# A change to a kernel

A Trainium2 kernel in raw Bass. Each change is traced through the code before it is run; then its result is given, and at the end why.

## The inputs

From the reference program:

~~~python
kernel_name = 'mk_perceiver_d4_seqx_r4_96a312'
~~~

The reference program's inputs, by name, type and shape:

~~~text
x: float32 [8, 64, 256]
ctx_512: float32 [8, 1601, 128]
L0_xattn_ln1_g: float32 [256]
L0_xattn_ln1_b: float32 [256]
L0_xattn_ln2_g: float32 [256]
L0_xattn_ln2_b: float32 [256]
L0_xattn_a1_wq: float32 [16, 256, 32]
L0_xattn_a1_wk: float32 [16, 256, 32]
L0_xattn_a1_wv: float32 [16, 256, 32]
L0_xattn_a1_li1_w: float32 [512, 256]
L0_xattn_a1_li1_b: float32 [256]
L0_xattn_a1_lnx_g: float32 [256]
L0_xattn_a1_lnx_b: float32 [256]
L0_xattn_a1_lny_g: float32 [256]
L0_xattn_a1_lny_b: float32 [256]
L0_xattn_a1_ln3_g: float32 [256]
L0_xattn_a1_ln3_b: float32 [256]
L0_xattn_a1_li2_w: float32 [256, 1024]
L0_xattn_a1_li2_b: float32 [1024]
L0_xattn_a1_li3_w: float32 [1024, 256]
L0_xattn_a1_li3_b: float32 [256]
L0_xattn_a2_wq: float32 [16, 256, 32]
L0_xattn_a2_wk: float32 [16, 128, 32]
L0_xattn_a2_wv: float32 [16, 128, 32]
L0_xattn_a2_li1_w: float32 [512, 256]
L0_xattn_a2_li1_b: float32 [256]
L0_xattn_a2_lnx_g: float32 [256]
L0_xattn_a2_lnx_b: float32 [256]
L0_xattn_a2_lny_g: float32 [128]
L0_xattn_a2_lny_b: float32 [128]
L0_xattn_a2_ln3_g: float32 [256]
L0_xattn_a2_ln3_b: float32 [256]
L0_xattn_a2_li2_w: float32 [256, 1024]
L0_xattn_a2_li2_b: float32 [1024]
L0_xattn_a2_li3_w: float32 [1024, 256]
L0_xattn_a2_li3_b: float32 [256]
L0_attn_Wqkv: float32 [256, 768]
L0_attn_bqkv: float32 [768]
L0_attn_Wo: float32 [256, 256]
L0_attn_bo: float32 [256]
L0_attn_gamma: float32 [256]
L0_attn_beta: float32 [256]
L0_ffn_Wg: float32 [256, 8]
L0_ffn_W1: float32 [8, 256, 352]
L0_ffn_W2: float32 [8, 256, 352]
L0_ffn_W3: float32 [8, 352, 256]
L0_ffn_Ws1: float32 [256, 704]
L0_ffn_Ws2: float32 [256, 704]
L0_ffn_Ws3: float32 [704, 256]
L1_xattn_Wq: float32 [256, 256]
L1_xattn_bq: float32 [256]
L1_xattn_Wk: float32 [128, 256]
L1_xattn_bk: float32 [256]
L1_xattn_Wv: float32 [128, 256]
L1_xattn_bv: float32 [256]
L1_attn_time_decay: float32 [256]
L1_attn_time_first: float32 [256]
L1_attn_time_mix_k: float32 [256]
L1_attn_time_mix_v: float32 [256]
L1_attn_time_mix_r: float32 [256]
L1_attn_Wk: float32 [256, 256]
L1_attn_Wv: float32 [256, 256]
L1_attn_Wr: float32 [256, 256]
L1_attn_Wo: float32 [256, 256]
L1_ffn_w_router: float32 [256, 8]
L1_ffn_w1: float32 [8, 256, 1024]
L1_ffn_w2: float32 [8, 1024, 256]
L1_ffn_bias: float32 [1, 1, 256]
L2_xattn_Wq: float32 [256, 1024]
L2_xattn_Wk: float32 [128, 1024]
L2_xattn_Wv: float32 [128, 1024]
L2_xattn_Wo: float32 [1024, 256]
L2_xattn_bo: float32 [256]
L2_attn_Wq: float32 [256, 256]
L2_attn_Wk: float32 [256, 256]
L2_attn_Wv: float32 [256, 256]
L2_attn_Wu: float32 [256, 256]
L2_attn_bu: float32 [256]
L2_ffn_gate_w: float32 [8, 256]
L2_ffn_w1: float32 [8, 256, 256]
L2_ffn_b1: float32 [8, 256]
L2_ffn_w2: float32 [8, 256, 256]
L2_ffn_b2: float32 [8, 256]
L2_ffn_w3: float32 [8, 256, 256]
L2_ffn_b3: float32 [8, 256]
L2_ffn_sw1: float32 [256, 256]
L2_ffn_sb1: float32 [256]
L2_ffn_sw2: float32 [256, 256]
L2_ffn_sb2: float32 [256]
L2_ffn_sw3: float32 [256, 256]
L2_ffn_sb3: float32 [256]
L3_xattn_Wq: float32 [256, 256]
L3_xattn_Wkv: float32 [512, 128]
L3_xattn_Wo: float32 [256, 256]
L3_attn_Wq: float32 [256, 256]
L3_attn_bq: float32 [256]
L3_attn_Wk: float32 [256, 256]
L3_attn_bk: float32 [256]
L3_attn_Wv: float32 [256, 256]
L3_attn_bv: float32 [256]
L3_attn_Wd: float32 [256, 256]
L3_attn_bd: float32 [256]
L3_ffn_gate_w: float32 [16, 256]
L3_ffn_w_gate_up: float32 [16, 256, 256]
L3_ffn_w_down: float32 [16, 128, 256]
L3_ffn_shared_w_gate: float32 [704, 256]
L3_ffn_shared_w_up: float32 [704, 256]
L3_ffn_shared_w_down: float32 [256, 704]
L3_ffn_shared_gate_w: float32 [1, 256]
~~~

## The kernel

This version passes the check below. Parts that the changes do not touch are left out, as marked.

~~~python
from collections import namedtuple
from contextlib import ExitStack, contextmanager
import numpy as np
import concourse.bass as bass
from concourse import mybir
ACT = mybir.ActivationFunctionType
ALU = mybir.AluOpType
AX = mybir.AxisListType
F32 = mybir.dt.float32
F32R = mybir.dt.float32r
U32 = mybir.dt.uint32
P = 128
B, S, D = 8, 64, 256
N = B * S
NT = N // P
KC = D // P
KEYS, CD = 1601, 128
KCH = -(-KEYS // P)
KPAD = KCH * P
KEVEN = KEYS + KEYS % 2
# ... lines 21 to 23 left out
BANK = 512
# ... lines 25 to 41 left out
        self.engine, self.sem, self.count = engine, sem, 0
# ... lines 43 to 46 left out
class Weights:
    def __init__(self, region, fields):
        self.region, self.fields = region, fields
    def __call__(self, name, rows=P):
        at, width = self.fields[name]
# ... lines 52 to 61 left out
def perceiver_kernel(nc, dram, packs, out):
    with ExitStack() as stack:
# ... lines 64 to 74 left out
        ident = sb("ident", [P, P])
# ... lines 76 to 88 left out
        ps = stack.enter_context(nc.psum_tensor("ps", [P, 8, BANK], F32))
# ... lines 90 to 105 left out
        with signals(nc, "x_landed", "filled", "made") as (x_landed, filled, made), nc.Block() as block:
# ... lines 107 to 112 left out
            def _(pool):
                pool.memset(ident[:], 0.0).then_inc(filled, 1)
# ... lines 115 to 177 left out
        def dense(products, pool=None, dve=None, act=None, sync=None):
            def nth(n):
                return sum(p[3] == products[n][3] for p in products[:n + 1])
            with signals(nc, "product_ready", "taken_by_scalar", "taken_by_vector") as \
# ... lines 182 to 205 left out
                def _(scalar):
                    for n, (terms, rows, cols, engine, take) in enumerate(products):
                        if engine == "act":
                            scalar.wait_ge(product_ready, n + 1)
                            take(nc.scalar, ps[0:rows, n % 8, 0:cols]).then_inc(taken_by_scalar, 1)
# ... lines 211 to 213 left out
                def _(vector):
                    if dve is not None:
                        dve(vector)
                    for n, (terms, rows, cols, engine, take) in enumerate(products):
                        if engine == "dve":
                            vector.wait_ge(product_ready, n + 1)
                            take(nc.vector, ps[0:rows, n % 8, 0:cols]).then_inc(taken_by_vector, 1)
# ... lines 221 to 253 left out
        def rows_to_norms(products, norms, turned, pool=None):
            per = len(norms)
            with signals(nc, "chain", "product_ready", "var_ready", "std_ready", "z_ready", "turned_ready") as \
# ... lines 257 to 282 left out
                def _(dve):
                    link = Chain(dve, chain)
                    turn = {}
# ... lines 286 to 292 left out
                    def apply(t, n):
                        src, z, add, affine = norms[n]
                        dve.wait_ge(std_ready, turn[t, n])
# ... lines 296 to 303 left out
                    for step in range(NT + per):
                        if step < NT:
                            dve.wait_ge(product_ready, step + 1)
# ... lines 307 to 347 left out
        def values_by_head(src, w, dst, dh, engine="both"):
# ... lines 349 to 356 left out
        def self_attention(qT, kT, v, oT, scale, dh, maskT=None, columns=None):
            PAIRS = H // 2
# ... lines 359 to 361 left out
            with ExitStack() as own, signals(nc, *names) as \
# ... lines 363 to 365 left out
                probs = sb("probs", [P, 2, PAIRS, P], where=own)
# ... lines 367 to 373 left out
                with nc.Block() as block:
                    @block.tensor
                    def _(pe):
                        def scores(t):
                            if t:
                                pe.wait_ge(shifted, t)
                            for i in range(4):
                                for j in range(4):
                                    for half in range(2):
                                        rows = slice(HP * j, HP * j + HP)
                                        at = (2 * t + half) * S
                                        last = pe.matmul(ps[half * S:half * S + S, j, i * S:(i + 1) * S],
                                                         qT[rows, i, at:at + S], kT[rows, i, at:at + S],
                                                         start=True, stop=True)
                            last.then_inc(scores_ready, 1)
                        def turn(t):
                            pe.wait_ge(shifted, t + 1)
                            for g in range(2):
                                if t:
                                    pe.wait_ge(exp_ready, 2 * t - 1 + g)
                                for i in range(4):
                                    pair = 2 * (4 * g + i)
                                    last = pe.transpose(ps[:, 4 + g, i * P:(i + 1) * P],
                                                        less[:, t % 2, pair:pair + 2, :].rearrange("p h k -> p (h k)"),
                                                        ident[:])
                                last.then_inc(turned_ready, 1)
                        def values(t):
# ... lines 401 to 425 left out
                        def turn_out(t):
                            pe.wait_ge(normal_ready, 2 * t + 2)
                            for c in range(chunks):
                                at = (2 + c % 2) * P
# ... lines 430 to 444 left out
                    if maskT is not None:
                        @block.gpsimd
                        def _(pool):
                            for t in range(NT):
                                if t >= 2:
                                    pool.wait_ge(out_ready, t - 1)
                                for g in range(2):
                                    at = slice(4 * g, 4 * g + 4)
# ... lines 453 to 458 left out
                    def _(act):
                        def exponents(t):
                            if t >= 2:
                                act.wait_ge(out_ready, t - 1)
                            for g in range(2):
                                act.wait_ge(turned_ready, 2 * t + g + 1)
                                nc.scalar.activation(probs[:, t % 2, 4 * g:4 * g + 4, :],
                                                     ps[:, 4 + g, :].rearrange("p (n r) -> p n r", r=P),
                                                     ACT.Exp, scale=scale).then_inc(exp_ready, 1)
# ... lines 468 to 485 left out
                    def _(dve):
                        link = Chain(dve, chain)
                        def shift(t):
                            dve.wait_ge(scores_ready, t + 1)
# ... lines 490 to 512 left out
        def three_passes(pe, out, high, low, moving_high, moving_low, start, stop):
            pe.matmul(out, high, moving_high, start=start, stop=False)
            pe.matmul(out, high, moving_low, start=False, stop=False)
            return pe.matmul(out, low, moving_high, start=False, stop=stop)
        PARTS = [range(0, 4), range(4, 8), range(8, 12), range(12, KCH)]
        def keys_in(chunk):
            return P if chunk < KCH - 1 else KLAST
        def one_head_attention(q, term, keysT, keys, landed):
            PAIRS = B // 2
            names = ("chain", "scores_half", "scores_ready", "top_ready", "probs_half", "probs_ready", "turned_ready",
                     "turned_act", "turned_dve", "value_ready", "value_kept", "value_turned", "value_stored")
            with ExitStack() as own, signals(nc, *names) as \
                    (chain, scores_half, scores_ready, top_ready, probs_half, probs_ready, turned_ready,
                     turned_act, turned_dve, value_ready, value_kept, value_turned, value_stored):
                probs = sb("probs", [P, 2, KEYS], where=own)
                probsT = sb("probsT", [P, KCH, P], where=own)
                value = sb("value", [P, 2, CD], where=own)
# ... lines 530 to 533 left out
                flat = ps[:, 0:4, :].rearrange("p n k -> p (n k)")
                half_cols = slice(0, 2 * BANK), slice(2 * BANK, KEYS)
                with nc.Block() as block:
                    @block.tensor
                    def _(pe):
                        def scores(p):
                            pe.wait_ge(landed[p], 64)
                            for n in range(4):
                                if p and n in (0, 2):
                                    pe.wait_ge(probs_ready if n else probs_half, p)
                                w = min(BANK, KEYS - n * BANK)
                                for half in range(2):
                                    rows = slice(half * S, half * S + S)
                                    last = pe.matmul(ps[rows, n, 0:w], q[:, 2 * p * S + half * S:2 * p * S + half * S + S],
                                                     keysT[p][:, half, n * BANK:n * BANK + w], start=True, stop=True)
                                if n == 1:
                                    last.then_inc(scores_half, 1)
                            last.then_inc(scores_ready, 1)
                        def turn_part(p, g):
# ... lines 553 to 555 left out
                            for k, chunk in enumerate(PARTS[g]):
                                w = keys_in(chunk)
                                last = pe.transpose(ps[0:w, 4 + g % 2, k * P:(k + 1) * P],
                                                    probs[:, p % 2, chunk * P:chunk * P + w], ident[:])
                            last.then_inc(turned_ready, 1)
                        def values(p):
                            if p:
                                pe.wait_ge(value_kept, p)
                            for k in range(KCH):
                                if k % 4 == 0:
                                    pe.wait_ge(turned_act if (k // 4) % 2 else turned_dve, 2 * p + k // 8 + 1)
                                w = keys_in(k)
                                for half in range(2):
                                    rows = slice(half * S, half * S + S)
                                    last = pe.matmul(ps[rows, 6, 0:CD], probsT[0:w, k, rows], keys[p][0:w, half, k, :],
                                                     start=(k == 0), stop=(k == KCH - 1))
                            last.then_inc(value_ready, 1)
                        def turn_value(p):
# ... lines 574 to 576 left out
                            pe.transpose(ps[:, 7, 0:P], value[:, p % 2, :], ident[:]).then_inc(value_turned, 1)
                        scores(0)
                        for p in range(PAIRS):
                            pe.wait_ge(probs_half, p + 1)
                            turn_part(p, 0)
                            turn_part(p, 1)
                            if p + 1 < PAIRS:
                                scores(p + 1)
# ... lines 585 to 589 left out
                            values(p)
                        turn_value(PAIRS - 1)
                    @block.scalar
                    def _(act):
                        def exponents(p):
                            i = p % 2
                            act.wait_ge(top_ready, p + 1)
                            if p >= 2:
                                act.wait_ge(turned_ready, 4 * (p - 1))
                            for half in range(2):
                                cols = half_cols[half]
                                nc.scalar.activation(probs[:, i, cols], flat[:, cols], ACT.Exp, bias=ntop[:, i:i + 1],
                                                     accum_out=total[:, i, half:half + 1])\
                                    .then_inc(probs_ready if half else probs_half, 1)
                        def copy_turned(p, g):
                            act.wait_ge(turned_ready, 4 * p + g + 1)
                            w, n = keys_in(PARTS[g][-1]), len(PARTS[g])
                            nc.scalar.activation(probsT[0:w, PARTS[g][0]:PARTS[g][0] + n, :],
# ... lines 608 to 612 left out
                        exponents(0)
                        for p in range(PAIRS):
                            if p:
                                act.wait_ge(value_ready, p)
                            copy_turned(p, 1)
                            if p + 1 < PAIRS:
                                exponents(p + 1)
# ... lines 620 to 624 left out
                    def _(dve):
                        link = Chain(dve, chain)
                        def maximum(p):
                            i = p % 2
                            dve.wait_ge(scores_half, p + 1)
                            dve.tensor_reduce(top[:, i, 0:1], flat[:, half_cols[0]], AX.X, ALU.max).then_inc(chain, 1)
                            link.count += 1
                            dve.wait_ge(scores_ready, p + 1)
                            link(dve.tensor_reduce(top[:, i, 1:2], flat[:, half_cols[1]], AX.X, ALU.max))
                            link(dve.tensor_scalar(top[:, i, 2:3], top[:, i, 0:1], top[:, i, 1:2], None, ALU.max))
                            link(dve.tensor_tensor(top[:, i, 3:4], top[:, i, 2:3], term[:, p:p + 1], ALU.add))
                            dve.tensor_tensor(ntop[:, i:i + 1], term[:, p:p + 1], top[:, i, 3:4], ALU.subtract)\
                                .then_inc(top_ready, 1)
                        def copy_turned(p, g):
                            dve.wait_ge(turned_ready, 4 * p + g + 1)
                            dve.tensor_copy(probsT[:, PARTS[g][0]:PARTS[g][0] + 4, :],
                                            ps[:, 4, :].rearrange("p (k r) -> p k r", r=P)).then_inc(turned_dve, 1)
                        maximum(0)
                        for p in range(PAIRS):
                            i = p % 2
                            if p:
                                dve.wait_ge(value_ready, p)
                            copy_turned(p, 0)
                            if p + 1 < PAIRS:
                                maximum(p + 1)
# ... lines 650 to 653 left out
                            dve.wait_ge(value_ready, p + 1)
                            if p >= 2:
                                dve.wait_ge(value_turned, p - 1)
                            dve.tensor_scalar(value[:, i, :], ps[:, 6, 0:CD], rtotal[:, i:i + 1], None, ALU.mult)\
                                .then_inc(value_kept, 1)
        @contextmanager
        def context_keys(keysT, keys, project):
            names = "keysT_landed", "keys_landed", "first_high", "first_low"
            with ExitStack() as own, signals(nc, *names) as (keysT_landed, keys_landed, first_high, first_low):
                cTh, cTl = (sb(n, [P, 2, KEVEN], F32R, own) for n in ("cTh", "cTl"))
                ch, cl = (sb(n, [P, 2, KCH * CD], F32R, own) for n in ("ch", "cl"))
# ... lines 665 to 674 left out
                with ExitStack() as early:
                    first_keys = sb("first_keys", [P, KPAD], where=early)
                    fetch_keysT(nc.sync, 0).then_inc(keysT_landed, 16)
                    fetch_keys(nc.sync, 0, first_keys).then_inc(keys_landed, 16)
                    project(lambda pool: split_first(pool, keysT_landed, 1, raw[:, 0:KEVEN], cTh[:, 0], cTl[:, 0]),
                            lambda pool: split_first(pool, keys_landed, 2, first_keys[:], ch[:, 0], cl[:, 0]))
                yield ContextKeys(cTh, cTl, ch, cl, raw, fetch_keysT, fetch_keys)
        def cross_attention(q, scale, context, sums, gain=None):
            PER, UNITS = H // 2, H
            STEPS, COUPLES = B // 2, H // 2
            LEAD = 290
            SPLIT = LEAD + BANK
            names = ("top_step", "raw_landed", "high_ready", "low_ready", "high_staged", "high_seen", "staged",
                     "scores_half", "scores_ready", "top_ready", "probs_half", "probs_ready", "turned_ready", "high_kept",
                     "low_kept", "value_part", "value_ready", "value_kept")
            with ExitStack() as own, signals(nc, *names) as \
                    (top_step, raw_landed, high_ready, low_ready, high_staged, high_seen, staged,
                     scores_half, scores_ready, top_ready, probs_half, probs_ready, turned_ready, high_kept,
                     low_kept, value_part, value_ready, value_kept):
                cTh, cTl, ch, cl, raw = context.cTh, context.cTl, context.ch, context.cl, context.raw
                qh, ql = (sb(n, [P, 2, 2 * P], F32R, own) for n in ("qh", "ql"))
                probs = normed[:, 0:KEYS], sb("probs", [P, KEYS], where=own)[:]
                pTh, pTl = (sb(n, [P, KCH, 2, P], F32R, own) for n in ("pTh", "pTl"))
                top = sb("top", [P, 2, 2], where=own)
                ntop = sb("ntop", [P, 2], where=own)
                flat = ps[:, 0:4, :].rearrange("p n k -> p (n k)")[:, BANK - LEAD:]
# ... lines 701 to 707 stand in the diff
                    with engine.Fori(1, STEPS) as step:
                        body(step, False)
                with nc.Block() as block:
                    @block.sync
                    def _(sp):
                        context.fetch_keysT(sp, 1).then_inc(raw_landed, 16)
                        with sp.Fori(1, B - 1) as b:
                            sp.wait_ge(low_ready, 2 * b - 1)
                            context.fetch_keys(sp, b).then_inc(raw_landed, 16)
# ... lines 717 to 721 left out
                    def _(pool):
# ... lines 723 to 726 left out
                        def stage(c, batch, k, early):
                            if not early:
                                pool.wait_ge(scores_ready, 2 * (c - 1))
                            pool.tensor_copy(qh[:, k % 2].rearrange("p (h s) -> p h s", s=S),
# ... lines 731 to 734 left out
                            pool.tensor_tensor(ql[:, k % 2].rearrange("p (h s) -> p h s", s=S),
                                               q[:, 4 * (k % 4):4 * (k % 4) + 4, bass.ds(batch * S, S)],
                                               qh[:, k % 2].bitcast(F32).rearrange("p (h s) -> p h s", s=S),
                                               ALU.subtract).then_inc(staged, 1)
                        def body(step, first, final=False):
                            for k in range(COUPLES):
                                i, at = k // 4, k % 4
                                n = 2 * (2 * step + i)
                                stage(step * COUPLES + k, 2 * step + i, k, first and k < 2)
                                if final and i:
                                    continue
                                if at == 1:
                                    low(n, cTl[:, 1 - i], cTh[:, 1 - i])
                                if at == 3:
                                    low(n + 1, cl[:, 1 - i], ch[:, 1 - i])
                        body(0, True)
                        with pool.Fori(1, STEPS - 1) as step:
                            body(step, False)
# ... lines 753 to 805 stand in the diff
                                c = step * COUPLES + u // 2
                                i = ((u - 2) % UNITS) // PER
                                new_batch = None
# ... lines 809 to 844 stand in the diff
                            act.wait_ge(raw_landed, 16 * (n + 1))
                            nc.scalar.activation(dst, raw[:, 0:dst.shape[1]], ACT.Copy).then_inc(high_ready, 1)
                        def exponents(v, slot, early, half):
                            if half == 0:
                                act.wait_ge(top_ready, v + 1)
                                if not early:
                                    act.wait_ge(turned_ready, 4 * (v - 1))
                            cols = half_cols[half]
                            nc.scalar.activation(probs[slot][:, cols], flat[:, cols], ACT.Exp,
                                                 bias=ntop[:, slot:slot + 1], scale=scale,
                                                 accum_out=sums[:, bass.ds(2 * v + half, 1)])\
                                .then_inc(probs_ready if half else probs_half, 1)
                        def keep(g, v, slot, c=None):
                            act.wait_ge(turned_ready, 4 * v + g + 1)
                            if c is not None:
                                act.wait_ge(value_ready if g == 3 else value_part, c if g == 3 else 3 * (c - 1) + g + 1)
# ... lines 861 to 867 stand in the diff
                                v = step * UNITS + u
                                c = step * COUPLES + u // 2
                                i, at = u // PER, (u // 2) % 4
                                n = 2 * (2 * step + i)
# ... lines 872 to 883 stand in the diff
                                if at == 2 and not (final and i):
                                    high(n + 1, ch[:, 1 - i])
# ... lines 886 to 894 stand in the diff
                        body(STEPS - 1, False, True)
                        last = STEPS * UNITS - 1
                        for g in range(4):
# ... lines 898 to 906 stand in the diff
                            dve.wait_ge(top_step, 2 * v + 2)
                            dve.tensor_scalar(ntop[:, slot:slot + 1], top[:, slot, 0:1], top[:, slot, 1:2], -scale,
                                              ALU.max, ALU.mult).then_inc(top_ready, 1)
                        def low(g, v, slot):
                            dve.wait_ge(high_kept, 4 * v + g + 1)
                            w, n = keys_in(PARTS[g][-1]), len(PARTS[g])
# ... lines 913 to 919 stand in the diff
                            dst = q[:, 4 * k:4 * k + 4, bass.ds(batch * S, S)]
                            src = value_psum.rearrange("p (h s) -> p h s", s=S)
                            if gain is None:
                                dve.tensor_copy(dst, src).then_inc(value_kept, 1)
                            else:
                                dve.tensor_scalar(dst, src, gain, None, ALU.mult).then_inc(value_kept, 1)
                        def body(step, first):
                            for u in range(0, UNITS, 2):
# ... lines 928 to 933 stand in the diff
                                if before:
# ... lines 935 to 940 stand in the diff
                                if before:
                                    store(c - 1, 2 * step + (u - 2) // PER, ((u - 2) // 2) % 4)
                                low(2, v, 0)
                                low(3, v, 0)
                        loop_steps(dve, body)
                        last = STEPS * UNITS - 1
                        for g in range(4):
                            low(g, last, 1)
                        store(STEPS * COUPLES - 1, B - 1, 3)
        def late_values(wv, q, oT, dh, sums, beta=None):
            per = P // dh
            M, PAIRS = H // per, H // 2
            names = ("cleared", "added", "inverted", "products", "rows_ready", "rows_high", "rows_low", "heads_ready",
                     "spread_ready", "shares_kept", "taken", "column_ready", "column_kept")
            with ExitStack() as own, signals(nc, *names) as \
# ... lines 956 to 964 left out
                with nc.Block() as block:
                    @block.gpsimd
                    def _(pool):
                        pool.memset(inverse[:], 0.0).then_inc(cleared, 1)
                        pick = ident[0:2 * 32, 0:2 * 32].rearrange("p (e j) -> p j e", e=2)[:, 0:PAIRS, :]
# ... lines 970 to 972 left out
                    def _(pe):
# ... lines 974 to 990 left out
                        for b in range(B):
                            for e in range(2):
                                last = pe.matmul(ps[32 * e:32 * e + 32, 6, b * S:b * S + S], inverse[:, b, :],
                                                 ident[:, e * S:e * S + S], start=True, stop=True)
                        last.then_inc(rows_ready, 1)
                        if beta is not None:
# ... lines 997 to 1008 left out
                    def _(act):
                        act.wait_ge(rows_ready, 1)
                        nc.scalar.activation(rh[:], rows_psum, ACT.Copy).then_inc(rows_high, 1)
                        if beta is not None:
# ... lines 1013 to 1018 left out
                        for m in range(M):
# ... lines 1020 to 1023 left out
                            if beta is not None and m:
                                finish(m - 1)
                        if beta is not None:
# ... lines 1027 to 1083 left out
        def experts(held, router, routed, kind, count, hidden, down_bias=None, norm=True):
            bias = down_bias is not None
# ... lines 1086 to 1094 left out
            with ExitStack() as own, signals(nc, *names) as \
# ... lines 1096 to 1116 left out
                with nc.Block() as block:
# ... lines 1118 to 1167 left out
                    def _(pe):
# ... lines 1169 to 1179 left out
                        def first_product(e, slot, turn_, first):
                            pe.wait_ge(guide_low, e + 1)
                            for c in range(chunks):
# ... lines 1183 to 1186 left out
                                for half in range(2):
                                    for k in range(KC):
                                        at = (half * KC + k) * hidden + c * P
# ... lines 1190 to 1195 left out
                        def second_product(e, slot, turn_, first):
# ... lines 1197 to 1200 left out
                            for t in range(NT):
                                if not first:
                                    pe.wait_ge(added, (e - 1) * NT + t + 1)
                                for c in range(chunks):
                                    w = width(c)
                                    rows, cols = slice(t * P, t * P + P), slice(c * D, c * D + D)
# ... lines 1207 to 1354 left out
                sb("first", [P, NT, count], where=where), sb("second", [P, NT, count], where=where),
# ... lines 1356 to 1362 left out
        def route_on_vector(dve, link, room, logits, combine, kind, exp_wanted, exp_done, picked=None):
# ... lines 1364 to 1366 left out
            if kind == "pair":
                scores = logits
            else:
# ... lines 1370 to 1376 left out
                scores = small[:]
# ... lines 1378 to 1421 left out
        def rotary_projections(w, qT, kT, v, dh, biases):
            names = ("cleared", "offset_part", "rows_ready", "values_ready", "turned_by", "added", "rows_turned", "kept",
                     "values_kept")
            with ExitStack() as own, signals(nc, *names) as \
# ... lines 1426 to 1436 left out
                with nc.Block() as block:
                    @block.tensor
                    def _(pe):
# ... lines 1440 to 1446 left out
                        def values(t):
                            if t >= 2:
                                pe.wait_ge(values_kept, t - 1)
                            for k in range(KC):
                                last = pe.matmul(ps[:, 2 + t % 2, 0:D], xT[:, k, t * P:(t + 1) * P], wv[:, k, :],
                                                 start=(k == 0), stop=(k == KC - 1))
                            last.then_inc(values_ready, 1)
                        def turn(t):
                            pe.wait_ge(added, t + 1)
                            if t >= 2:
                                pe.wait_ge(kept, 2 * (t - 1))
                            for part in range(2):
                                flat = wide[:, t % 2, part].rearrange("p h d -> p (h d)")
                                for i in range(4):
                                    last = pe.transpose(ps[:, 4 + 2 * (t % 2) + part, i * P:(i + 1) * P],
                                                        flat[:, i * P:(i + 1) * P], ident[:])
                                last.then_inc(rows_turned, 1)
# ... lines 1464 to 1605 left out
        def context_normaliser():
# ... lines 1607 to 1610 left out
            with ExitStack() as own, signals(nc, *names) as \
# ... lines 1612 to 1617 left out
                def flat(t, g):
# ... lines 1619 to 1640 left out
                def invert(dve, g):
                    dve.wait_ge(std_ready, g + 1)
                    dve.reciprocal(flat(rdev, g), flat(dev, g)).then_inc(rdev_ready, 1)
# ... lines 1644 to 1657 left out
                def deviations(act, n):
                    if n in (1, 6, 11):
                        g = n // 5
                        act.wait_ge(var_ready, g + 1)
                        nc.scalar.activation(flat(dev, g), flat(dev, g), ACT.Sqrt).then_inc(std_ready, 1)
# ... lines 1663 to 1679 left out
                def store_row(sp, b):
# ... lines 1681 to 1684 left out
                    sp.dma_start(dram["z"][b].rearrange("p (k d) -> p k d", d=CD), z[:, b]).then_inc(z_stored, 16)
# ... lines 1686 to 1688 left out
                def turn(gamma, beta):
                    with ExitStack() as late, nc.Block() as block:
                        zT = sb("zT", [P, B, KEVEN], where=late)
                        def cols(g):
# ... lines 1693 to 1719 left out
                        def _(act):
                            for b in range(B):
                                for g in (0, 2):
                                    at = cols(g)
# ... lines 1724 to 1727 left out
                        def _(dve):
                            for b in range(B):
                                for g in (1, 3):
                                    at = cols(g)
# ... lines 1732 to 1739 left out
        def inner_attention(name, rotary, biases, out_row, before, after, norms, first_split):
# ... lines 1741 to 1743 left out
            with ExitStack() as tmp:
# ... lines 1745 to 1749 left out
                values = values_by_head(xT, w.chunks("wv", KC), v, dh)
# ... lines 1751 to 1814 left out
        def recurrence(fetch_ahead):
# ... lines 1816 to 1819 left out
            with ExitStack() as tmp:
# ... lines 1821 to 1830 left out
                keep = sb("keep", [P, KC, N], where=tmp)
# ... lines 1832 to 1839 left out
                with signals(nc, *names) as \
# ... lines 1841 to 1854 left out
                    def _(pool):
# ... lines 1856 to 1858 left out
                        for c in range(KC):
                            pool.wait_ge(exponents, 2 * c + 2)
# ... lines 1861 to 1872 left out
                    def _(act):
# ... lines 1874 to 1883 left out
                        for c in range(KC):
                            act.wait_ge(arguments, c + 1)
                            nc.scalar.activation(keep[:, c, :], keep[:, c, :], ACT.Exp).then_inc(exponents, 1)
                            nc.scalar.activation(new[:, c, :], new[:, c, :], ACT.Exp).then_inc(exponents, 1)
# ... lines 1888 to 1900 left out
                    def _(dve):
                        link = Chain(dve, chain)
                        link(dve.tensor_scalar(rest[:], mix, -1.0, 1.0, ALU.mult, ALU.add))
                        for m in range(3):
# ... lines 1905 to 1907 left out
                            for c in range(KC):
                                here = mixed[:, m, c, :].rearrange("p (b s) -> p b s", s=S)
                                before = xT[:, c, :].rearrange("p (b s) -> p b s", s=S)
# ... lines 1911 to 1916 left out
                        for c in range(KC):
# ... lines 1918 to 1923 left out
                            dve.memset(keep[:, c, 0:N:S], -1e38).then_inc(arguments, 1)
                        for c in range(KC):
                            link(dve.memset(top[:, c, 0:N:S], -1e38))
                            dve.scalar_tensor_tensor(out=gap[:, c, :], in0=k[:, c, :], scalar=w("first")[:, c:c + 1],
                                                     in1=top[:, c, 0:N], op0=ALU.add, op1=ALU.subtract).then_inc(gaps, 1)
                        for c in range(KC):
                            dve.wait_ge(exponents, 2 * c + 2)
# ... lines 1931 to 1969 left out
        def capacity_experts(held):
# ... lines 1971 to 1977 left out
            with ExitStack() as own:
# ... lines 1979 to 1988 left out
                with ExitStack() as inner, signals(nc, *names) as \
# ... lines 1990 to 1995 left out
                    def turned_bank(t, g):
# ... lines 1997 to 2012 left out
                            def turn(t):
                                pe.wait_ge(weighed, t + 1)
                                if t >= 2:
                                    pe.wait_ge(turned_kept, 2 * (t - 1))
                                for g in range(2):
                                    for i in range(4):
                                        last = pe.transpose(ps[:, turned_bank(t, g), i * P:(i + 1) * P],
                                                            shares[:, t % 2, 4 * g + i, :], ident[:])
                                    last.then_inc(turned_ready, 1)
# ... lines 2022 to 2072 left out
                            def keep(t):
                                for g in range(2):
                                    act.wait_ge(turned_ready, 2 * t + g + 1)
                                    nc.scalar.activation(shareT[:, 4 * g:4 * g + 4, t * P:(t + 1) * P],
                                                         ps[:, turned_bank(t, g), :].rearrange("p (e s) -> p e s", s=P),
                                                         ACT.Copy).then_inc(turned_kept, 1)
# ... lines 2079 to 2216 left out
    at = np.arange(S)
# ... lines 2218 to 2288 left out
        at, place = 0, {}
# ... lines 2290 to 2310 left out
~~~

## The check

Each version is built for the chip and then run in the instruction-level simulator with its race detector on. The run must end, and the outputs must be finite and agree with the reference within bounds. A version can fail by a data race, a semaphore race, a deadlock, NaN or inf, wrong values, a read of memory that it has not written, or a refusal by the build. The simulator fills memory that was never written with NaN and refuses most reads of bytes that still belong to an earlier tile. The race detector takes semaphore waits and drains, with what follows from them, as order. Queue order serves between TensorE's matmuls and transposes, except in the row-tile case below; on another engine it does not order a compute instruction's write after an earlier compute instruction's read, whatever the distance. It also counts as data races, when nothing orders them, two engines on one PSUM bank and 32-partition quadrant, reads included; two matmuls from different row tiles of one tiling mode into one bank and quadrant; and two Pool instructions in which different Q7 cores both read or both write the same 16 partitions, the cores being counted from each operand's start partition. A wait on an engine's compute instruction covers its earlier compute instructions. Most reads of SBUF or PSUM bytes last written under another tensor's name are refused, padding included.

## Change 1, to the kernel above

~~~diff
--- before.py
+++ after.py
@@ -701,7 +701,7 @@
                 score_cols = [slice(0, LEAD), slice(LEAD, SPLIT), slice(SPLIT, SPLIT + BANK),
                               slice(SPLIT + BANK, KEVEN)]
                 half_cols = slice(0, SPLIT), slice(SPLIT, KEYS)
-                turned_bank = (4, 5, 7, 4), (5, 7, 4, 5)
+                turned_psum = ps[:, 4, :], ps[:, 5, :], ps[:, 7, :], ps[:, 0, 0:P]
                 value_psum = ps[:, 6, 0:2 * P]
                 def loop_steps(engine, body):
                     body(0, True)
@@ -753,53 +753,61 @@
                         body(STEPS - 1, False, True)
                     @block.tensor
                     def _(pe):
-                        def scores(u, step, first):
+                        def scores(u, step, first, beside):
                             i = u // PER
                             v = step * UNITS + u
                             if u % PER == 0 and not (first and u == 0):
                                 pe.wait_ge(low_ready, 2 * (2 * step + i) - 1)
                             if u % 2 == 0:
                                 pe.wait_ge(staged, step * COUPLES + u // 2 + 1)
-                            k, at = (u // 2) % 2, (u % 2) * P
+                            k, at = (u // 2) % 2, slice((u % 2) * P, (u % 2) * P + P)
                             for n in range(4):
                                 if n in (0, 2) and not (first and u == 0):
                                     pe.wait_ge(probs_ready if n else probs_half, v)
-                                last = three_passes(pe, flat[:, score_cols[n]], qh[:, k, at:at + P],
-                                                    ql[:, k, at:at + P], cTh[:, i, score_cols[n]],
-                                                    cTl[:, i, score_cols[n]], True, True)
+                                cols = score_cols[n]
+                                pe.matmul(flat[:, cols], qh[:, k, at], cTh[:, i, cols], start=True, stop=False)
+                                beside(3 * n)
+                                pe.matmul(flat[:, cols], qh[:, k, at], cTl[:, i, cols], start=False, stop=False)
+                                beside(3 * n + 1)
+                                last = pe.matmul(flat[:, cols], ql[:, k, at], cTh[:, i, cols], start=False, stop=True)
                                 if n == 1:
                                     last.then_inc(scores_half, 1)
-                            last.then_inc(scores_ready, 1)
-                        def turn(g, v, slot):
-                            for k, chunk in enumerate(PARTS[g]):
-                                w = keys_in(chunk)
-                                last = pe.transpose(ps[0:w, turned_bank[slot][g], k * P:(k + 1) * P],
-                                                    probs[slot][:, chunk * P:chunk * P + w], ident[:])
-                            last.then_inc(turned_ready, 1)
-                        def turn_first(g, v, early=False):
-                            if g == 0 and not early:
-                                pe.wait_ge(low_kept, 4 * v - 1)
-                            if g == 1 and not early:
-                                pe.wait_ge(low_kept, 4 * v)
-                            if g == 3:
-                                pe.wait_ge(low_kept, 4 * v + 1)
-                            turn(g, v, 0)
-                        def turn_second(g, v):
-                            pe.wait_ge(low_kept, 4 * v + (-2, -1, 0, 1)[g])
-                            turn(g, v, 1)
-                        def values(g, c, i, early=False, new_batch=None):
-                            if g == 0 and not early:
+                                if n == 3:
+                                    last.then_inc(scores_ready, 1)
+                                beside(3 * n + 2)
+                        def turn(g, k, v, slot, first=False):
+                            if k == 0 and not first:
+                                pe.wait_ge(low_kept, 4 * (v - 1) + g + 1)
+                            chunk = PARTS[g][k]
+                            w = keys_in(chunk)
+                            last = pe.transpose(turned_psum[g][0:w, k * P:(k + 1) * P],
+                                                probs[slot][:, chunk * P:chunk * P + w], ident[:])
+                            if chunk == PARTS[g][-1]:
+                                last.then_inc(turned_ready, 1)
+                        def values(chunk, c, i, beside=None, early=False, new_batch=None):
+                            g = chunk // 4
+                            if chunk == 0 and not early:
                                 pe.wait_ge(value_kept, c)
                             if new_batch is not None:
                                 pe.wait_ge(low_ready, 2 * new_batch)
-                            pe.wait_ge(low_kept, 4 * (2 * c + 1) + g + 1)
-                            for chunk in PARTS[g]:
-                                w = keys_in(chunk)
-                                moving = [t[0:w, chunk].rearrange("p u r -> p (u r)") for t in (pTh, pTl)]
-                                at = slice(chunk * CD, chunk * CD + CD)
-                                last = three_passes(pe, value_psum, ch[0:w, i, at], cl[0:w, i, at],
-                                                    moving[0], moving[1], chunk == 0, chunk == KCH - 1)
-                            last.then_inc(value_ready if g == 3 else value_part, 1)
+                            if chunk % 4 == 0:
+                                pe.wait_ge(low_kept, 4 * (2 * c + 1) + g + 1)
+                            w = keys_in(chunk)
+                            th, tl = (t[0:w, chunk].rearrange("p u r -> p (u r)") for t in (pTh, pTl))
+                            at = slice(chunk * CD, chunk * CD + CD)
+                            pe.matmul(value_psum, ch[0:w, i, at], th, start=chunk == 0, stop=False)
+                            if beside is not None:
+                                beside(3 * chunk)
+                            pe.matmul(value_psum, ch[0:w, i, at], tl, start=False, stop=False)
+                            if beside is not None:
+                                beside(3 * chunk + 1)
+                            last = pe.matmul(value_psum, cl[0:w, i, at], th, start=False, stop=chunk == KCH - 1)
+                            if chunk == PARTS[g][-1]:
+                                last.then_inc(value_ready if g == 3 else value_part, 1)
+                            if beside is not None:
+                                beside(3 * chunk + 2)
+                        def alone(n):
+                            pass
                         def body(step, first):
                             for u in range(0, UNITS, 2):
                                 v = step * UNITS + u
@@ -809,36 +817,48 @@
                                 if (u - 2) % PER == 0 and not (first and u == 2):
                                     new_batch = 2 * step + (u - 2) // PER
                                 if first and u == 0:
-                                    scores(u, step, first)
-                                    scores(u + 1, step, first)
+                                    scores(u, step, first, alone)
+                                    scores(u + 1, step, first, alone)
                                     for g in range(4):
-                                        turn_first(g, v, True)
+                                        for k in range(len(PARTS[g])):
+                                            turn(g, k, v, 0, True)
                                     continue
-                                pe.wait_ge(probs_half, v)
-                                turn_second(0, v - 1)
-                                scores(u, step, first)
-                                turn_second(1, v - 1)
-                                turn_second(2, v - 1)
-                                values(0, c - 1, i, first and u == 2, new_batch)
-                                turn_second(3, v - 1)
-                                values(1, c - 1, i)
-                                scores(u + 1, step, first)
-                                turn_first(0, v)
-                                turn_first(1, v)
-                                values(2, c - 1, i)
-                                turn_first(2, v)
-                                values(3, c - 1, i)
-                                turn_first(3, v)
+                                def second_with_scores(n):
+                                    if n < 4:
+                                        turn(0, n, v - 1, 1)
+                                    elif n >= 8:
+                                        turn(1, n - 8, v - 1, 1)
+                                def second_with_values(n):
+                                    if n < 8 and n % 2 == 0:
+                                        turn(2, n // 2, v - 1, 1)
+                                    elif n == 8:
+                                        turn(3, 0, v - 1, 1)
+                                def first_with_values(n):
+                                    if 15 <= n < 19:
+                                        turn(0, n - 15, v, 0)
+                                    elif 19 <= n < 23:
+                                        turn(1, n - 19, v, 0)
+                                    elif 25 <= n < 33 and n % 2:
+                                        turn(2, (n - 25) // 2, v, 0)
+                                    elif n == 36:
+                                        turn(3, 0, v, 0)
+                                scores(u, step, first, second_with_scores)
+                                values(0, c - 1, i, second_with_values, first and u == 2, new_batch)
+                                for chunk in range(1, 4):
+                                    values(chunk, c - 1, i, second_with_values)
+                                values(4, c - 1, i)
+                                scores(u + 1, step, first, alone)
+                                for chunk in range(5, KCH):
+                                    values(chunk, c - 1, i, first_with_values)
                         loop_steps(pe, body)
                         last = STEPS * UNITS - 1
                         c = STEPS * COUPLES - 1
                         pe.wait_ge(probs_ready, last + 1)
                         for g in range(4):
-                            turn_second(g, last)
-                        values(0, c, 1)
-                        values(1, c, 1)
-                        values(2, c, 1)
-                        values(3, c, 1)
+                            for k in range(len(PARTS[g])):
+                                turn(g, k, last, 1)
+                        for chunk in range(KCH):
+                            values(chunk, c, 1)
                     @block.scalar
                     def _(act):
                         def high(n, dst):
@@ -861,7 +881,7 @@
                             w, n = keys_in(PARTS[g][-1]), len(PARTS[g])
                             nc.scalar.activation(
                                 pTh[0:w, PARTS[g][0]:PARTS[g][0] + n, slot, :],
-                                ps[0:w, turned_bank[slot][g], 0:n * P].rearrange("p (k r) -> p k r", r=P),
+                                turned_psum[g][0:w, 0:n * P].rearrange("p (k r) -> p k r", r=P),
                                 ACT.Copy).then_inc(high_kept, 1)
                         def body(step, first, final=False):
                             for u in range(0, UNITS, 2):
@@ -872,12 +892,11 @@
                                 before = not (first and u == 0)
                                 if before:
                                     keep(0, v - 1, 1)
-                                if before:
                                     keep(1, v - 1, 1)
-                                    keep(2, v - 1, 1)
                                 exponents(v, 0, first and u < 2, 0)
                                 exponents(v, 0, first and u < 2, 1)
                                 if before:
+                                    keep(2, v - 1, 1)
                                     keep(3, v - 1, 1)
                                 if at == 0 and not (final and i):
                                     high(n, cTh[:, 1 - i])
@@ -886,9 +905,9 @@
                                 keep(0, v, 0, c if before else None)
                                 keep(1, v, 0, c if before else None)
                                 exponents(v + 1, 1, first and u < 2, 0)
-                                exponents(v + 1, 1, first and u < 2, 1)
                                 keep(2, v, 0, c if before else None)
                                 keep(3, v, 0, c if before else None)
+                                exponents(v + 1, 1, first and u < 2, 1)
                         body(0, True)
                         with act.Fori(1, STEPS - 1) as step:
                             body(step, False)
@@ -898,9 +917,10 @@
                             keep(g, last, 1)
                     @block.vector
                     def _(dve):
-                        def maximum(v, slot):
+                        def maximum_of_half(v, slot):
                             dve.wait_ge(scores_half, v + 1)
                             dve.tensor_reduce(top[:, slot, 0:1], flat[:, half_cols[0]], AX.X, ALU.max).then_inc(top_step, 1)
+                        def maximum(v, slot):
                             dve.wait_ge(scores_ready, v + 1)
                             dve.tensor_reduce(top[:, slot, 1:2], flat[:, half_cols[1]], AX.X, ALU.max)\
                                 .then_inc(top_step, 1)
@@ -913,7 +933,7 @@
                             at = slice(PARTS[g][0], PARTS[g][0] + n)
                             dve.tensor_tensor(
                                 pTl[0:w, at, slot, :],
-                                ps[0:w, turned_bank[slot][g], 0:n * P].rearrange("p (k r) -> p k r", r=P),
+                                turned_psum[g][0:w, 0:n * P].rearrange("p (k r) -> p k r", r=P),
                                 pTh[0:w, at, slot, :].bitcast(F32), ALU.subtract).then_inc(low_kept, 1)
                         def store(c, batch, k):
                             dve.wait_ge(value_ready, c + 1)
@@ -928,6 +948,7 @@
                                 v = step * UNITS + u
                                 c = step * COUPLES + u // 2
                                 before = not (first and u == 0)
+                                maximum_of_half(v, 0)
                                 if before:
                                     low(0, v - 1, 1)
                                 maximum(v, 0)
@@ -935,6 +956,7 @@
                                     low(1, v - 1, 1)
                                     low(2, v - 1, 1)
                                     low(3, v - 1, 1)
+                                maximum_of_half(v + 1, 1)
                                 maximum(v + 1, 1)
                                 low(0, v, 0)
                                 low(1, v, 0)
~~~

### Trace

1. The hunks, in order.
 - `turned_bank` becomes `turned_psum`: banks 4, 5 and 7 for parts 0 to 2, and `ps[:, 0, 0:P]` (bank 0) for part 3.
 - PE `scores` now splits its three passes and calls `beside(0..11)`. It signals scores_half and scores_ready.
 - PE `turn` goes chunk by chunk and waits on low_kept at k == 0. `values` goes chunk by chunk on bank 6, with low_kept, value_part and value_ready.
 - PE `body` is reordered, with the turns woven into scores and values; the tail goes chunk by chunk.
 - ACT `keep` and DVE `low` read through `turned_psum[g]`.
 - ACT `body`: keep(2, v-1) moves after both exponents(v), and exponents(v+1) half 1 moves after keep(3, v).
 - DVE: `maximum` is split into `maximum_of_half` (top_step) and `maximum`. The first half now comes before low(0, v-1).

2. Space in bank 0. `flat` starts at `BANK - LEAD` = 222. score_cols[0] is flat 0:290, which is bank 0 columns 222:512. score_cols[1] is flat 290:802, bank 1. The last scores go to banks 2 and 3. half_cols[0] = 0:802 covers banks 0 and 1. Part 3 holds one chunk, PARTS[3] = range(12, 13), with one P-wide block in bank 0 columns 0:128. The bytes are disjoint from flat, so nothing is overwritten. The bank is shared, however, and the part's rows start at partition 0, so quadrant 0 is shared at least. The value of KLAST stands in left-out lines, but any value leaves quadrant 0 used.

3. Does a transpose break an open accumulation group? The Trainium skill's PSUM page says a start clears the written-bits of the whole bank and its quadrants, so a turn into bank 0 inside the n = 0 group would lose a partial sum. `second_with_scores` runs turn(0) at beside 0..3 (bank 4) and turn(1) at beside 8..11 (bank 5). Neither is in banks 0 to 3. During `values` the open group is in bank 6, and the turns go to banks 4, 5, 7 and 0. The woven part 3 turns sit in `values`, at n == 8 and n == 36, with no scores group open. Arithmetic is intact.

4. Coverage of the beside indices. second_with_values is passed for chunks 0..3, n = 0..11: n = 0, 2, 4, 6 give turn(2, 0..3), and n = 8 gives turn(3, 0). first_with_values is passed for chunks 5..12, n = 15..38: 15..18 turn 0, 19..22 turn 1, 25, 27, 29, 31 turn 2, 36 turn 3. Every chunk is turned once per unit, and turned_ready increments come in the order g = 0, 1, 2, 3. The counts `4 * v + g + 1` hold.

5. Are the probs written before the turns read them? turn(0, v-1) at beside 0 follows `pe.wait_ge(probs_half, v)`, which covers columns 0:802, and chunks 0..3 read 0:512. turn(1, v-1) starts at beside 8, inside n = 2 and after the probs_ready wait of v. It reads 512:1024, so it is covered. turn(0, v) follows scores(v+1), which waited probs_ready v+1. Closed.

6. First trip on PE: scores(0), scores(1), then `turn(g, k, v, 0, True)` for g = 0..3. With first True, the line `if k == 0 and not first` skips the low_kept wait, and no other wait stands between scores(1) and turn(3, 0, 0). The last PE waits before it are in scores(1): probs_half >= 1 and probs_ready >= 1, both about unit 0's exponents.

7. Who else touches bank 0 then? On DVE the first trip is maximum_of_half(0, 0), maximum(0, 0), and then `maximum_of_half(v + 1, 1)`, that is `dve.wait_ge(scores_half, 2)` followed by `dve.tensor_reduce(top[:, slot, 0:1], flat[:, half_cols[0]], ...)`. It reads bank 0 columns 222:512 on all partitions. The wait orders it after scores(1) n = 1. Nothing orders it with PE's transpose into bank 0, since PE waits for no top_step, top_ready or probs_half of unit 1. Is there an indirect chain? probs_half >= 2 would give one, but it is first waited for in scores(2), after the turn. So the PE write of part 3 and the DVE read of bank 0 are unordered in quadrant 0. ACT's exponents(1) half 0 reads `flat[:, 0:802]` and is likewise unordered with that transpose. The PSUM page names a TensorE write beside a VectorE or ScalarE read in one bank and quadrant as a collision even at disjoint columns.

8. Second place, u = 2, v = 2. turn(3, 0, 0) has fired. PE then goes to scores(2) n = 0, waiting `probs_half` >= 2, and writes bank 0. ACT issues exponents(1, half 0), keep(2, 0), keep(3, 0), exponents(1, half 1). Thus probs_half = 2 comes before keep(3, 0) reads `turned_psum[3]` in bank 0. DVE low(3, 0) waits high_kept 4 and is later still. In n = 0 PE waits low_kept only at beside(0), for >= 1. A second collision is open.

9. Middle trip, v = 10. turn(3, 0, 9, 1) comes at n == 8. Then values(3), values(4) with low_kept >= 4*9+2 = 38, and scores(11) n = 0 with probs_half >= 11. ACT has exponents(10, half 0) before keep(3, 9), and low(3, 9) would be low_kept 40. So scores(11) may write bank 0 while keep(3, 9) reads it. This is the same fault in the steady state. In the tail, turn(3, 0, last) follows a probs_ready wait of last + 1. Both exponents are then complete, and they depend on the maxima, so that access is ordered.

10. Could a deadlock be met first? In the steady trip ACT needs top_ready v+1 for exponents(v). DVE gives it after low(0, v-1), which needs keep(0, v-1), and ACT runs that first. turn(0, v-1) inside scores(v) needs low_kept 4(v-2)+1, met in the previous trip. scores(v) n = 2 needs probs_ready v, from exponents(v-1, half 1) after keep(3, v-2). keep(3, v-2) needs turned_ready from n == 36, already issued, and value_ready from chunk 12 of the same `values` series. chunk 12 waits low_kept 4(v-3)+4, set by low(3, v-3), which DVE runs before maximum_of_half(v-1, 1). No cycle appears.

11. Semaphores. top_step is raised by DVE alone, in the order 2v+1, 2v+2. low_kept and turned_ready have one raising engine each. Moving maximum_of_half earlier does not touch a top slot still in use: the top_step wait of v-1 covers the earlier DVE instruction that produced ntop of v-2. No semaphore race shows.

12. Operands. The part 3 reads have n = 1, and 0:1*P is 128 columns, which fits `ps[:, 0, 0:P]`. Rows 0:w match those written. No unwritten read and no illegal engine access is found.

13. Weighing. Values, counts and progress hold. The first fault met is in the first trip: the transpose of part 3 into bank 0 against DVE's maximum over, and ACT's exponentials of, unit 1's first half. The missing order is in the code, not dependent on timing, and the later scores against keep(3) and low(3) repeat it. The forecast is a PSUM bank conflict, reported as a data race.

Verdict before the run: it fails with a data race (chance of passing: 3 in 100).

### Result

The version failed with a data race.

~~~text
PsumBankConflict: PSUM bank conflict (core 0): PE WRITE(ps) and the earlier DVE READ(ps) both use PSUM bank 0, partitions 0-31, and nothing orders them: the earlier instruction is DVE instruction #331 and engine PE is only synchronized with DVE instructions through #330.
Prior Instruction I-5468 : DVE TensorReduce wait:S[scores_half_of14]>=2 out=[dt.float32@top_2_set+2:[[4, 128], [1, 1]]] in=[dt.float32@ps_set+222:[[4096, 128], [1, 802]]] op=AluOpType.max axis=AxisListType.X  update:S[top_step_of14]++1
Current Instruction I-2250 :  PE Matmult out=[dt.float32@ps_set:[[4096, 65], [1, 128]]] in=[dt.float32@ident_1_set:[[128, 128], [1, 128]], dt.float32@normed_1_set+1536:[[2048, 128], [1, 65]]] start_tensor_calc=True stop_tensor_calc=True is_transpose=True tile_size=(128, 128) tile_position=(0, 0)  update:S[turned_ready_of14]++1
~~~

## Trying a fix

Steps 6 and 7 found it: the 65-row transpose into bank 0, partitions 0-31, meets the `TensorReduce` waiting for `scores_half` 2, DVE instruction #331, with PE synchronized only through #330. Part 3 needs a bank outside the scores; bank 4, reused once part 0 is consumed, also cures steps 8 and 9.

~~~diff
--- before.py
+++ after.py
@@ -702,5 +702,5 @@
                               slice(SPLIT + BANK, KEVEN)]
                 half_cols = slice(0, SPLIT), slice(SPLIT, KEYS)
-                turned_psum = ps[:, 4, :], ps[:, 5, :], ps[:, 7, :], ps[:, 0, 0:P]
+                turned_psum = ps[:, 4, :], ps[:, 5, :], ps[:, 7, :], ps[:, 4, 0:P]
                 value_psum = ps[:, 6, 0:2 * P]
                 def loop_steps(engine, body):
@@ -777,6 +777,6 @@
                                 beside(3 * n + 2)
                         def turn(g, k, v, slot, first=False):
-                            if k == 0 and not first:
-                                pe.wait_ge(low_kept, 4 * (v - 1) + g + 1)
+                            if k == 0 and (g == 3 or not first):
+                                pe.wait_ge(low_kept, 4 * v + (0, -2, -1, 1)[g])
                             chunk = PARTS[g][k]
                             w = keys_in(chunk)
~~~

Part 3 now waits for `low_kept` 4v + 1, after both readers of part 0, and the next part 0 waits for 4v, after both readers of part 3. The first trip keeps the part 3 wait. The new risk is deadlock: at n == 36 PE waits for `low(0, v)`, but DVE runs that before `store`, and `keep(0, v)` needs only the finished `value_part`. No cycle shows; a hidden fault in left-out lines remains possible. Chance of passing: 90 in 100.

The patched version passed the check.

The pass confirms that moving part 3 to bank 4 removes the conflict and that the new waits cause no deadlock in the simulator; the patched version was not run on a chip. The patch cures the fault. It gives up part 3's own place: parts 0 and 3 wait for each other's readers. "needs only the finished `value_part`" is false: `keep` also waits for `turned_ready`, which PE has raised for part 0 by n == 18. No other place needs mending.

## Why change 1 failed

The rule that decides the case comes from the check's statement: two engines on one PSUM bank and quadrant need an order between them, reads included and whatever the columns. Before the change part 3 stood in bank 4 or 5, outside the scores' banks, and `if g == 3:` made it wait for part 0's low even in the first trip.

The results on a chip can be harmed: the Trainium skill's PSUM page reports a collision error and wrong read data when a TensorE write meets a VectorE read in one bank and quadrant, at disjoint columns too. Whether these two overlap in time was not measured.

The trace in hindsight. The verdict before the run was right. Steps 6 and 7 decided it and hold. Step 2 left KLAST open; the message's rows settle it, and quadrant 0 was enough. The further conflicts of steps 7 to 9, ACT's exponentials of unit 1 and scores(2) or scores(11) against keep(3), follow from the printed waits but are not run in the failing version. The patched version has none of them, since part 3 has left bank 0. The failing run stopped too early to test step 10; the patched version ran to its end with the same order of work and longer waits for parts 0 and 3, which supports the finding of no cycle.

To carry over. When a change moves a PSUM buffer into free columns of a bank in use, list every engine that touches that bank and quadrant and find what orders each pair of accesses from two different engines, directly or through a chain of waits, first trip included; disjoint columns do not help.
